# A change to a kernel

A Trainium2 kernel in Tile for eight cores. Each change is traced through the code before it is run; then its result is given, and at the end why.

## The inputs

From the reference program:

~~~python
kernel_name = 'mk_adaln_d1_jaxref_r8_6dfbe1'
~~~

The reference program's inputs, by name, type and shape, before any split over the cores:

~~~text
L0_attn_x: bfloat16 [4, 512, 128]
L0_attn_Wqkv: bfloat16 [384, 128]
L0_attn_bqkv: bfloat16 [384]
L0_attn_gq: bfloat16 [128]
L0_attn_gk: bfloat16 [128]
L0_attn_Wout: bfloat16 [128, 128]
L0_attn_bout: bfloat16 [128]
L0_attn_gout: bfloat16 [128]
L0_ffn_w_router: bfloat16 [8, 128]
L0_ffn_w_gate: bfloat16 [8, 256, 128]
L0_ffn_w_up: bfloat16 [8, 256, 128]
L0_ffn_w_down: bfloat16 [8, 128, 256]
L0_ffn_ln_gamma: bfloat16 [128]
L0_ffn_ln_beta: bfloat16 [128]
L0_c: bfloat16 [4, 128]
L0_wmod: bfloat16 [128, 768]
~~~

## The kernel

This version passes the check below.

~~~python
import numpy as np
import concourse.bass as bass
from concourse import mybir
from concourse.libnrt import (
    PhysicalAddress,
    get_dma_mask_from_physical,
    logical_to_physical_core_id,
)
from concourse.masks import make_identity
F32 = mybir.dt.float32
BF16 = mybir.dt.bfloat16
ACT = mybir.ActivationFunctionType
ALU = mybir.AluOpType
P = 128
GROUPS = [list(range(8))]
def input_shard_spec():
    return {
        "L0_attn_x": (("core_a", "core_b"), None, None),
        "L0_c": (("core_a", "core_b"), None),
    }
def _const_pack():
    eye = np.eye(P, dtype=np.float32)
    perm = np.concatenate([eye[:, 0::2], eye[:, 1::2]], axis=1)
    swap = np.concatenate([eye[:, 1::2], eye[:, 0::2]], axis=1)
    kd_head = (np.arange(P) % 64) // 4
    vd_head = np.arange(P) // 8
    mask = (kd_head[:, None] == vd_head[None, :]).astype(np.float32)
    mask16 = (kd_head[:, None] == np.arange(16)[None, :]).astype(np.float32)
    return np.concatenate([perm, swap, 0.5 * eye, mask, mask16], axis=1)
def _rope_angles():
    inv = 1.0 / (10000.0 ** (np.arange(0, 8, 2, dtype=np.float32) / 8.0))
    return np.outer(np.arange(512, dtype=np.float32), inv).astype(np.float32)
def _rope_k():
    f = _rope_angles()
    c, s = np.tile(np.cos(f), (1, 16)), np.tile(np.sin(f), (1, 16))
    t = np.concatenate([c, -s, s, c], axis=1)
    t = t.reshape(2, P, 2, 256).transpose(1, 0, 2, 3)
    return np.ascontiguousarray(t.reshape(P, 1024))
def _rope_q():
    f = _rope_angles()
    c, s = np.tile(np.cos(f), (1, 32)), np.tile(np.sin(f), (1, 32))
    s[:, :64] *= -1.0
    t = np.stack([c, s])
    t = t.reshape(2, 2, P, 2, P).transpose(1, 4, 0, 3, 2)
    return np.ascontiguousarray(t.reshape(2 * P, 512))
def kernel(tc, ins, outs):
    import ml_dtypes
    nc = tc.nc
    V, S, T, G, SP = nc.vector, nc.scalar, nc.tensor, nc.gpsimd, nc.sync
    bf = ml_dtypes.bfloat16
    cpack_d = nc.inline_tensor(_const_pack().astype(bf), name="cpack")
    ropek_d = nc.inline_tensor(_rope_k().astype(bf), name="ropek")
    ropeq_d = nc.inline_tensor(_rope_q().astype(bf), name="ropeq")
    x_d, out_d = ins["L0_attn_x"], outs[0]
    wqkv_d = ins["L0_attn_Wqkv"]
    bqkv_d = ins["L0_attn_bqkv"]
    def as_row(ap):
        return ap.rearrange("(o d) -> o d", o=1)
    def as_col(ap):
        return ap.rearrange("(p o) -> p o", o=1)
    with (
        tc.sbuf_pool(name="sb", bufs=1) as sb,
        tc.sbuf_pool(name="wk", bufs=3) as wk,
    ):
        def t_(shape, dt, name):
            return sb.tile(shape, dt, name=name)
        halfp = T.partition_id() % 2
        xs = t_([P, 4, P], BF16, "xs")
        ccol = t_([P, 1], BF16, "ccol")
        wmod = t_([P, 768], BF16, "wmod")
        wq = t_([P, 3, P], BF16, "wq")
        ident = t_([P, P], BF16, "ident")
        cp = t_([P, 528], BF16, "cp")
        perm, swap, ihalf = cp[:, 0:128], cp[:, 128:256], cp[:, 256:384]
        mask, mask16 = cp[:, 384:512], cp[:, 512:528]
        gkb = t_([P, P], BF16, "gkb")
        brow = t_([1, 256], BF16, "brow")
        cols = t_([P, 2], BF16, "cols")
        rows = t_([P, 4, P], BF16, "rows")
        wo = t_([P, P], BF16, "wo")
        wr = t_([8, P], BF16, "wr")
        ropek = t_([P, 4, 256], BF16, "ropek")
        ropeq = t_([P, 2, 256], BF16, "ropeq")
        x_o = t_([P, 2, P], BF16, "x_o")
        with nc.allow_non_contiguous_dma(reason="small vectors"):
            SP.dma_start(ccol[:], as_col(ins["L0_c"][0, :]))
            SP.dma_start(xs[:].rearrange("p (h t) d -> p h t d", h=2), x_d[0, :, :].rearrange("(h p t) d -> p h t d", h=2, p=P, t=2))
            G.dma_start(wmod[:], ins["L0_wmod"][:, :])
            make_identity(nc, ident[:])
            SP.dma_start(wq[:], wqkv_d[:, :].rearrange("(j c) d -> c j d", j=3))
            SP.dma_start(brow[:], as_row(bqkv_d[128:384]))
            SP.dma_start(gkb[:], as_row(ins["L0_attn_gk"][:]).to_broadcast([P, P]))
            SP.dma_start(cp[:], cpack_d[:, :])
            half = SP.partition_id() % 2
            SP.dma_start(ropek[:], ropek_d[:, :].rearrange("p (i c) -> p i c", i=4))
            G.dma_start(cols[:, 0:1], as_col(bqkv_d[0:128]))
            G.dma_start(cols[:, 1:2], as_col(ins["L0_attn_gq"][:]))
            SP.dma_start(ropeq[:], ropeq_d[bass.ds(half * 128, 128), :].rearrange("p (s c) -> p s c", s=2))
            SP.dma_start(x_o[:], x_d[0, bass.ds(half * 256, 256), :].rearrange("(p t) d -> p t d", t=2))
            G.dma_start(wo[:], ins["L0_attn_Wout"][:, :])
            for i, n in enumerate(["L0_attn_gout", "L0_attn_bout"]):
                G.dma_start(rows[:, i, :], as_row(ins[n][:]).to_broadcast([P, P]))
            G.dma_start(wr[:], ins["L0_ffn_w_router"][:, :])
            for i, n in enumerate(["L0_ffn_ln_gamma", "L0_ffn_ln_beta"]):
                G.dma_start(rows[:, 2 + i, :], as_row(ins[n][:]).to_broadcast([P, P]))
        epsc = t_([P, 3], F32, "epsc")
        V.memset(epsc[:, 0:1], 1e-5)
        V.memset(epsc[:, 1:2], 1.1920929e-07)
        V.memset(epsc[:, 2:3], 1.1920929e-07 * 1e-12)
        eps_ln, eps_rms, eps_q = epsc[:, 0:1], epsc[:, 1:2], epsc[:, 2:3]
        warm = t_([P, 3], F32, "warm")
        S.activation(warm[:, 0:1], eps_ln, ACT.Silu)
        wgT = t_([P, 1, 2048], BF16, "wgT")
        wuT = t_([P, 1, 2048], BF16, "wuT")
        SP.dma_start_transpose(wgT[:], ins["L0_ffn_w_gate"][:, :, :].rearrange("e f d -> (e f) d"))
        SP.dma_start_transpose(wuT[:], ins["L0_ffn_w_up"][:, :, :].rearrange("e f d -> (e f) d"))
        wdT = t_([P, 2, 1024], BF16, "wdT")
        SP.dma_start_transpose(wdT[:], ins["L0_ffn_w_down"][:, :, :].rearrange("e d f -> (e d) f"))
        onesf = t_([P, P], F32, "onesf")
        V.memset(onesf[:], 1.0)
        meanf = t_([P, P], F32, "meanf")
        V.memset(meanf[:], -1.0 / P)
        ones_row = t_([1, P], BF16, "ones_row")
        V.memset(ones_row[:], 1.0)
        ones_col = t_([P, 1], BF16, "ones_col")
        V.memset(ones_col[:], 1.0)
        gath = t_([P, 8, 256], BF16, "gath")
        V.memset(gath[:], 0.0)
        def rsqrt(out, in_, scale, eps):
            n = in_.shape[-1]
            sd = wk.tile([P, 4], F32, name="sd")
            S.activation(sd[:, 0:n], in_, ACT.Sqrt, scale=scale, bias=eps)
            V.reciprocal(out, sd[:, 0:n])
            return sd
        with tc.psum_pool(name="ps", bufs=2) as ps, tc.psum_pool(name="pk", bufs=4) as pkp:
            st = t_([P, 4, 6], F32, "st")
            mv = t_([P, 4, 2], F32, "mv")
            rs = t_([P, 4], F32, "rs")
            xn = t_([P, 4, P], BF16, "xn")
            hT = t_([P, 4, P], BF16, "hT")
            for h in range(2):
                for i in (2 * h, 2 * h + 1):
                    V.bn_stats(st[:, i, :], xs[:, i, :])
                for i in (2 * h, 2 * h + 1):
                    V.bn_aggr(mv[:, i, :], st[:, i, :])
                rsqrt(rs[:, 2 * h : 2 * h + 2], mv[:, 2 * h : 2 * h + 2, 1], 1.0, eps_ln)
            sc32 = t_([P, 1], F32, "sc32")
            S.activation(sc32[:], ccol[:, 0:1], ACT.Silu)
            sc2 = t_([P, 2], BF16, "sc2")
            V.tensor_copy(sc2[:, 0:1], sc32[:])
            V.tensor_tensor(sc2[:, 1:2], sc32[:], sc2[:, 0:1], op=ALU.subtract)
            pm = ps.tile([P, 4], F32, tag="a", name="pm")
            for j, blk in enumerate([0, 1, 3, 4]):
                for k in range(2):
                    T.matmul(pm[:, j : j + 1], lhsT=wmod[:, blk * 128 : blk * 128 + 128], rhs=sc2[:, k : k + 1], start=(k == 0), stop=(k == 1))
            mcol = t_([P, 4], F32, "mcol")
            V.tensor_copy(mcol[:], pm[:])
            mc1 = t_([P, 4], F32, "mc1")
            V.tensor_scalar(mc1[:], pm[:], 1.0, None, op0=ALU.add)
            sa, ca1, sb_, cb1 = mcol[:, 0:1], mc1[:, 1:2], mcol[:, 2:3], mc1[:, 3:4]
            wqT = t_([P, 256], BF16, "wqT")
            wkT = t_([P, 384], BF16, "wkT")
            pw = ps.tile([P, 512], F32, tag="a", name="pw")
            ev, od = ident[:, bass.ds(0, 64, step=2)], ident[:, bass.ds(1, 64, step=2)]
            for b, m in enumerate([ev, od]):
                T.matmul(pw[:, b * 64 : b * 64 + 64], lhsT=wq[:, 1, :], rhs=m, start=True, stop=True)
            T.matmul(pw[:, 128:256], lhsT=wq[:, 2, :], rhs=ident[:], start=True, stop=True)
            pw2 = ps.tile([P, 256], F32, tag="b", name="pw2")
            for b, m in enumerate([ev, od, od, ev]):
                T.matmul(pw2[:, b * 64 : 64 + b * 64], lhsT=wq[:, 0, :], rhs=m, start=True, stop=True)
            two = "p (two i) -> p two i"
            gk_p = gkb[:].rearrange("p (i two) -> p two i", two=2)
            S.activation(wkT[:, 0:128], pw[:, 0:128], ACT.Copy)
            S.activation(wkT[:, 256:384], pw[:, 128:256], ACT.Copy)
            V.tensor_tensor(wkT[:, 128:256].rearrange(two, two=2), pw[:, 0:128].rearrange(two, two=2), gk_p, op=ALU.mult)
            S.activation(wqT[:], pw2[:], ACT.Copy)
            brk = t_([1, 384], BF16, "brk")
            bk_p = brow[0:1, 0:128].rearrange("p (i two) -> p two i", two=2)
            G.tensor_copy(brk[0:1, 0:128].rearrange(two, two=2), bk_p)
            G.tensor_tensor(brk[0:1, 128:256].rearrange(two, two=2), bk_p, gk_p[0:1], op=ALU.mult)
            G.tensor_copy(brk[0:1, 256:384], brow[0:1, 128:256])
            pks = [pkp.tile([P, 384], F32, tag="k", name=f"pk{i}") for i in range(4)]
            for i in range(4):
                T.matmul(pks[i][:], lhsT=ones_row[:], rhs=brk[0:1, :], start=True, stop=False)
            ptr = ps.tile([P, 4, P], BF16, tag="a", name="ptr")
            for i in range(4):
                V.tensor_scalar(xn[:, i, :], xs[:, i, :], mv[:, i, 0:1], rs[:, i : i + 1], op0=ALU.subtract, op1=ALU.mult)
                T.transpose(ptr[:, i, :], xn[:, i, :], ident[:])
            S.activation(hT[:, 0:2, :], ptr[:, 0:2, :], ACT.Identity, bias=sa, scale=ca1)
            V.tensor_scalar(hT[:, 2:4, :], ptr[:, 2:4, :], ca1, sa, op0=ALU.mult, op1=ALU.add)
            pc = ps.tile([P, 4], F32, tag="b", name="pc")
            T.matmul(pc[:, 0:2], lhsT=perm, rhs=cols[:], start=True, stop=True)
            T.matmul(pc[:, 2:4], lhsT=swap, rhs=cols[:], start=True, stop=True)
            qc = t_([P, 4], F32, "qc")
            V.tensor_copy(qc[:], pc[:])
            ropeqg = t_([P, 2, 256], BF16, "ropeqg")
            for s in range(2):
                V.tensor_scalar(ropeqg[:, s, :], ropeq[:, s, :], qc[:, 2 * s + 1 : 2 * s + 2], None, op0=ALU.mult)
            kf = t_([P, 4, P], BF16, "kf")
            v1 = t_([P, 4, 129], BF16, "v1")
            V.memset(v1[:, :, 128:129], 1.0)
            ssq = t_([P, 4], F32, "ssq")
            junk = t_([P, P], BF16, "junk")
            rk = t_([P, 4], F32, "rk")
            prod = t_([P, 4, 256], BF16, "prod")
            su = t_([P, 4, P], BF16, "su")
            for i in range(4):
                T.matmul(pks[i][:], lhsT=hT[:, i, :], rhs=wkT[:], start=False, stop=True)
            pq = ps.tile([P, 2, 256], F32, tag="b", name="pq")
            hTf = hT[:].rearrange("p i c -> p (i c)")
            for s in range(2):
                T.matmul(pq[:, s, :], lhsT=wqT[:, s * 128 : s * 128 + 128], rhs=hTf[:, bass.ds(halfp * 256, 256)], start=True, stop=True)
            for i in range(4):
                S.activation(junk[:], pks[i][:, 0:128], ACT.Square, accum_out=ssq[:, i : i + 1])
                if i % 2 == 1:
                    rsqrt(rk[:, i - 1 : i + 1], ssq[:, i - 1 : i + 1], 1.0 / 128, eps_rms)
            for i in range(4):
                pv = prod[:, i, :].rearrange("p (s c) -> p s c", s=2)
                V.tensor_tensor(pv, pks[i][:, 128:256].unsqueeze(1).to_broadcast([P, 2, 128]), ropek[:, i, :].rearrange("p (s c) -> p s c", s=2), op=ALU.mult)
                S.activation(v1[:, i, 0:128], pks[i][:, 256:384], ACT.Copy)
                pr = prod[:, i, :].rearrange("p (s u c) -> p s u c", s=2, u=2)
                V.tensor_tensor(su[:, i, :].rearrange("p (s c) -> p s c", s=2), pr[:, :, 0, :], pr[:, :, 1, :], op=ALU.add)
                V.tensor_scalar(kf[:, i, :], su[:, i, :], 0.0, rk[:, i : i + 1], op0=ALU.max, op1=ALU.mult)
            qa = t_([P, 2, 256], BF16, "qa")
            for s in range(2):
                V.scalar_tensor_tensor(qa[:, s, :], pq[:, s, :], qc[:, 2 * s : 2 * s + 1], ropeqg[:, s, :], op0=ALU.add, op1=ALU.mult)
            sqq = t_([P, 256], BF16, "sqq")
            S.activation(sqq[:], pq[:, 0, :], ACT.Square, bias=qc[:, 0:1])
            qs = t_([P, 256], BF16, "qs")
            V.tensor_tensor(qs[:], qa[:, 0, :], qa[:, 1, :], op=ALU.add)
            qfT = t_([P, 256], BF16, "qfT")
            V.tensor_scalar(qfT[:], qs[:], 0.0, None, op0=ALU.max)
            pkv = ps.tile([P, 129], F32, tag="b", name="pkv")
            for i in range(4):
                T.matmul(pkv[:], lhsT=kf[:, i, :], rhs=v1[:, i, :], start=(i == 0), stop=(i == 3))
            pss = ps.tile([P, 2], F32, tag="a", name="pss")
            for i in range(2):
                T.matmul(pss[:, i : i + 1], lhsT=sqq[:, i * 128 : i * 128 + 128], rhs=ones_col[:], start=True, stop=True)
            eq = t_([P, 2], F32, "eq")
            S.activation(eq[:], pss[:], ACT.Sqrt, scale=1e-12 / 128, bias=eps_q)
            kvm = t_([P, 144], BF16, "kvm")
            V.tensor_scalar(kvm[:, 128:144], mask16, pkv[:, 128:129], None, op0=ALU.mult)
            V.tensor_tensor(kvm[:, 0:128], pkv[:, 0:128], mask, op=ALU.mult)
            pden = ps.tile([P, 2, 144], F32, tag="b", name="pden")
            for i in range(2):
                T.matmul(pden[:, i, :], lhsT=qfT[:, i * 128 : i * 128 + 128], rhs=kvm[:], start=True, stop=True)
            den = t_([P, 2, 16], F32, "den")
            V.tensor_tensor(den[:], pden[:, :, 128:144], eq[:].unsqueeze(2).to_broadcast([P, 2, 16]), op=ALU.add)
            rden = t_([P, 2, 16], F32, "rden")
            V.reciprocal(rden[:], den[:])
            at = t_([P, 2, P], BF16, "at")
            paT = ps.tile([P, 256], BF16, tag="a", name="paT")
            atT = t_([P, 256], BF16, "atT")
            for i in range(2):
                V.tensor_tensor(at[:, i, :].rearrange("p (h e) -> p h e", h=16), pden[:, i, 0:128].rearrange("p (h e) -> p h e", h=16), rden[:, i, :].unsqueeze(2).to_broadcast([P, 16, 8]), op=ALU.mult)
                T.transpose(paT[:, i * 128 : i * 128 + 128], at[:, i, :], ident[:])
            V.tensor_copy(atT[:], paT[:])
            pg = pkp.tile([P, 256], F32, tag="k", name="pg")
            for j, blk in enumerate([2, 5]):
                for k in range(2):
                    T.matmul(pg[:, j * 128 : j * 128 + 128], lhsT=sc2[:, k : k + 1].to_broadcast([P, P]), rhs=wmod[:, blk * 128 : blk * 128 + 128], start=(k == 0), stop=(k == 1))
            gm = t_([P, 256], F32, "gm")
            gs = t_([P, 256], F32, "gs")
            gab = t_([P, 256], F32, "gab")
            S.activation(gm[:], pg[:], ACT.Abs, scale=2.0)
            V.tensor_scalar(gs[:], pg[:], 0.0, -0.5, op0=ALU.is_ge, op1=ALU.add)
            V.scalar_tensor_tensor(gab[:, 0:128], gm[:, 0:128], 0.5, gs[:, 0:128], op0=ALU.max, op1=ALU.mult)
            gag = t_([P, P], F32, "gag")
            G.tensor_tensor(gag[:], gab[:, 0:128], rows[:, 0, :], op=ALU.mult)
            gagb = t_([1, P], F32, "gagb")
            G.tensor_tensor(gagb[:], rows[0:1, 1, :], gag[0:1, :], op=ALU.mult)
            bor = t_([1, 256], BF16, "bor")
            G.tensor_copy(bor[0:1, 0:128], rows[0:1, 1, :])
            G.tensor_copy(bor[0:1, 128:256], gagb[:])
            woT = t_([P, 256], BF16, "woT")
            pwo = pkp.tile([P, P], F32, tag="k", name="pwo")
            T.matmul(pwo[:], lhsT=wo[:], rhs=ident[:], start=True, stop=True)
            V.tensor_copy(woT[:, 0:128], pwo[:])
            V.tensor_tensor(woT[:, 128:256], pwo[:], gag[:], op=ALU.mult)
            pwr = pkp.tile([P, 8], F32, tag="k", name="pwr")
            T.matmul(pwr[:], lhsT=wr[:], rhs=ident[0:8, 0:8], start=True, stop=True)
            pgc = pkp.tile([P, 2], F32, tag="k", name="pgc")
            T.matmul(pgc[:, 0:1], lhsT=gag[0:1, :], rhs=onesf[0:1, 0:1], start=True, stop=True)
            T.matmul(pgc[:, 1:2], lhsT=gagb[0:1, :], rhs=onesf[0:1, 0:1], start=True, stop=True)
            gcol = t_([P, 2], F32, "gcol")
            V.tensor_copy(gcol[:], pgc[:])
            wrf = t_([P, 2, 8], F32, "wrf")
            V.tensor_scalar(wrf[:, 0, :], pwr[:], cb1, None, op0=ALU.mult)
            V.tensor_scalar(wrf[:, 1, :], pwr[:], sb_, None, op0=ALU.mult)
            pct = pkp.tile([P, 2, 8], F32, tag="k", name="pct")
            T.matmul(pct[:, 0, :], lhsT=meanf[:], rhs=wrf[:, 0, :], start=True, stop=True)
            T.matmul(pct[:, 1, :], lhsT=onesf[:], rhs=wrf[:, 1, :], start=True, stop=True)
            wrc = t_([P, 3, 8], F32, "wrc")
            V.tensor_tensor(wrc[:, 0, :], pct[:, 0, :], wrf[:, 0, :], op=ALU.add)
            cc12 = t_([P, 2, 8], F32, "cc12")
            V.tensor_copy(cc12[:, 0, :], pct[:, 1, :])
            G.tensor_scalar(wrc[:, 1, :], wrc[:, 0, :], gcol[:, 0:1], None, op0=ALU.mult)
            G.tensor_scalar(wrc[:, 2, :], wrc[:, 0, :], gcol[:, 1:2], None, op0=ALU.mult)
            wrh = t_([P, 2, 8], BF16, "wrh")
            wrl = t_([P, 2, 8], BF16, "wrl")
            G.tensor_copy(wrh[:], wrc[:, 0:2, :])
            G.tensor_tensor(wrl[:], wrc[:, 0:2, :], wrh[:], op=ALU.subtract)
            pc2 = pkp.tile([P, 2, 8], F32, tag="k", name="pc2")
            T.matmul(pc2[:, 0, :], lhsT=onesf[:], rhs=wrc[:, 2, :], start=True, stop=True)
            T.matmul(pc2[:, 1, :], lhsT=wo[:], rhs=wrh[:, 1, :], start=True, stop=False)
            T.matmul(pc2[:, 1, :], lhsT=wo[:], rhs=wrl[:, 1, :], start=False, stop=True)
            V.tensor_copy(cc12[:, 1, :], pc2[:, 0, :])
            woR = t_([P, 2, 8], BF16, "woR")
            V.tensor_copy(woR[:, 0, :], pc2[:, 1, :])
            V.tensor_tensor(woR[:, 1, :], pc2[:, 1, :], woR[:, 0, :], op=ALU.subtract)
            pxo = pkp.tile([P, 256], BF16, tag="k", name="pxo")
            for i in range(2):
                T.transpose(pxo[:, i * 128 : i * 128 + 128], x_o[:, i, :], ident[:])
            xoT = t_([P, 256], BF16, "xoT")
            S.activation(xoT[:], pxo[:], ACT.Copy)
            pxr = pkp.tile([P, 2, 8], F32, tag="k", name="pxr")
            for i in range(2):
                T.matmul(pxr[:, i, :], lhsT=xoT[:, i * 128 : i * 128 + 128], rhs=wrh[:, 0, :], start=True, stop=False)
                T.matmul(pxr[:, i, :], lhsT=xoT[:, i * 128 : i * 128 + 128], rhs=wrl[:, 0, :], start=False, stop=True)
            xr = t_([P, 2, 8], F32, "xr")
            V.tensor_copy(xr[:], pxr[:])
            po = [ps.tile([P, 256], F32, tag="b", name=f"po{i}") for i in range(2)]
            so = t_([P, 2], F32, "so")
            for i in range(2):
                T.matmul(po[i][:], lhsT=ones_row[:], rhs=bor[:], start=True, stop=False)
            for i in range(2):
                T.matmul(po[i][:], lhsT=atT[:, i * 128 : i * 128 + 128], rhs=woT[:], start=False, stop=True)
                S.activation(junk[:], po[i][:, 0:128], ACT.Square, accum_out=so[:, i : i + 1])
            ppr = ps.tile([P, 2, 8], F32, tag="a", name="ppr")
            for i in range(2):
                for k in range(2):
                    T.matmul(ppr[:, i, :], lhsT=atT[:, i * 128 : i * 128 + 128], rhs=woR[:, k, :], start=(k == 0), stop=(k == 1))
            rro = t_([P, 2], F32, "rro")
            rsqrt(rro[:], so[:], 1.0 / 128, eps_rms)
            lg = t_([P, 2, 8], F32, "lg")
            V.tensor_tensor(lg[:], ppr[:], cc12[:, 1:2, :].to_broadcast([P, 2, 8]), op=ALU.add)
            x2 = t_([P, 2, P], F32, "x2")
            st2 = t_([P, 2, 6], F32, "st2")
            mv2 = t_([P, 2, 2], F32, "mv2")
            for i in range(2):
                V.scalar_tensor_tensor(x2[:, i, :], po[i][:, 128:256], rro[:, i : i + 1], x_o[:, i, :], op0=ALU.mult, op1=ALU.add)
                V.bn_stats(st2[:, i, :], x2[:, i, :])
                V.bn_aggr(mv2[:, i, :], st2[:, i, :])
            rs2 = t_([P, 2], F32, "rs2")
            sd2 = rsqrt(rs2[:], mv2[:, :, 1], 1.0, eps_ln)
            S.activation(warm[:, 1:2], sd2[:, 0:1], ACT.Silu)
            for i in range(2):
                V.scalar_tensor_tensor(lg[:, i, :], lg[:, i, :], rro[:, i : i + 1], xr[:, i, :], op0=ALU.mult, op1=ALU.add)
            for i in range(2):
                V.scalar_tensor_tensor(lg[:, i, :], lg[:, i, :], rs2[:, i : i + 1], cc12[:, 0, :], op0=ALU.mult, op1=ALU.add)
            x2b = t_([P, 2, P], F32, "x2b")
            xh = t_([P, 2, P], BF16, "xh")
            ptr2 = ps.tile([P, 256], BF16, tag="a", name="ptr2")
            for i in range(2):
                V.tensor_scalar(xh[:, i, :], x2[:, i, :], mv2[:, i, 0:1], rs2[:, i : i + 1], op0=ALU.subtract, op1=ALU.mult)
                T.transpose(ptr2[:, i * 128 : i * 128 + 128], xh[:, i, :], ident[:])
            h2T = t_([P, 256], BF16, "h2T")
            V.tensor_scalar(h2T[:], ptr2[:], cb1, sb_, op0=ALU.mult, op1=ALU.add)
            G.tensor_copy(gath[:, 0, 0:16], x2[:, 0, 0:16])
            mx = t_([P, 2, 8], F32, "mx")
            sm = t_([P, 2, 1], F32, "sm")
            z = t_([P, 2, 8], F32, "z")
            th = t_([P, 2, 8], F32, "th")
            ge = t_([P, 2, 8], F32, "ge")
            rw = t_([P, 2, 8], BF16, "rw")
            for i in range(2):
                V.max(mx[:, i, :], lg[:, i, :])
            V.tensor_tensor(sm[:], mx[:, :, 0:1], mx[:, :, 1:2], op=ALU.add)
            V.scalar_tensor_tensor(z[:], lg[:], 2.0, sm[:].to_broadcast([P, 2, 8]), op0=ALU.mult, op1=ALU.subtract)
            S.activation(th[:], z[:], ACT.Tanh, scale=0.5)
            V.tensor_tensor(ge[:], lg[:], mx[:, :, 1:2].to_broadcast([P, 2, 8]), op=ALU.is_ge)
            V.scalar_tensor_tensor(rw[:], th[:], 1.0, ge[:], op0=ALU.add, op1=ALU.mult)
            V.scalar_tensor_tensor(gab[:, 128:256], gm[:, 128:256], 0.5, gs[:, 128:256], op0=ALU.max, op1=ALU.mult)
            gbg = t_([P, P], F32, "gbg")
            G.tensor_tensor(gbg[:], gab[:, 128:256], rows[:, 2, :], op=ALU.mult)
            gbb = t_([P, P], F32, "gbb")
            G.tensor_tensor(gbb[:], gab[:, 128:256], rows[:, 3, :], op=ALU.mult)
            for i in range(2):
                G.tensor_tensor(x2b[:, i, :], x2[:, i, :], gbb[:], op=ALU.add)
        with (
            tc.psum_pool(name="pe", bufs=2) as pe,
            tc.psum_pool(name="py", bufs=1) as py,
        ):
            ys = [py.tile([P, P], F32, name=f"y{i}") for i in range(2)]
            xsc = t_([P, 8, 256], BF16, "xsc")
            hh = t_([P, 8, 512], BF16, "hh")
            def gate(e):
                pg_ = pe.tile([P, 2, 256], F32, tag="g", name="pg_")
                for c in range(2):
                    T.matmul(pg_[:, c, :], lhsT=wgT[:, 0, (2 * e + c) * 128 : (2 * e + c) * 128 + 128], rhs=h2T[:], start=True, stop=True)
                sg = wk.tile([P, 512], BF16, name="sg")
                S.activation(sg[:], pg_[:], ACT.Silu)
                return sg
            def scale(q):
                prw = pe.tile([P, 2, 256], F32, tag="r", name="prw")
                for k in range(2):
                    for i in range(2):
                        T.matmul(prw[:, k, i * 128 : i * 128 + 128], lhsT=rw[:, i, 2 * q + k : 2 * q + k + 1].to_broadcast([P, P]), rhs=ihalf, start=True, stop=True)
                dst, h2b = xsc[:, 2 * q : 2 * q + 2, :], h2T[:].unsqueeze(1).to_broadcast([P, 2, 256])
                if q == 0:
                    V.tensor_tensor(dst, h2b, prw[:], op=ALU.mult)
                else:
                    rwb = wk.tile([P, 2, 256], BF16, name="rwb")
                    S.activation(rwb[:], prw[:], ACT.Copy)
                    (V if q == 1 else G).tensor_tensor(dst, h2b, rwb[:], op=ALU.mult)
            def up(e, sg):
                pu_ = pe.tile([P, 2, 256], F32, tag="u", name="pu_")
                for c in range(2):
                    T.matmul(pu_[:, c, :], lhsT=wuT[:, 0, (2 * e + c) * 128 : (2 * e + c) * 128 + 128], rhs=xsc[:, e, :], start=True, stop=True)
                V.tensor_tensor(hh[:, e, :], sg[:], pu_[:], op=ALU.mult)
            def down(e):
                for i in range(2):
                    for c in range(2):
                        T.matmul(ys[i][:], lhsT=hh[:, e, c * 256 + i * 128 : c * 256 + i * 128 + 128], rhs=wdT[:, c, e * 128 : e * 128 + 128], start=(e == 0 and c == 0), stop=(e == 7 and c == 1))
            sgs = {}
            for step in range(10):
                if step < 8:
                    sgs[step] = gate(step)
                    if step < 4:
                        scale(step)
                if 1 <= step < 9:
                    up(step - 1, sgs[step - 1])
                if step >= 2:
                    down(step - 2)
            S.activation(warm[:, 2:3], sgs[7][:, 0:1], ACT.Sqrt, scale=0.0, bias=eps_ln)
            sty = t_([P, 2, 6], F32, "sty")
            mvy = t_([P, 2, 2], F32, "mvy")
            yg = t_([P, 2, P], F32, "yg")
            rry = t_([P, 2], F32, "rry")
            mine = t_([P, 256], BF16, "mine")
            for i in range(2):
                V.bn_stats(sty[:, i, :], ys[i][:])
            for i in range(2):
                V.bn_aggr(mvy[:, i, :], sty[:, i, :])
            rsqrt(rry[:], mvy[:, :, 1], 1.0, eps_ln)
            for i in range(2):
                V.scalar_tensor_tensor(yg[:, i, :], ys[i][:], mvy[:, i, 0:1], gbg[:], op0=ALU.subtract, op1=ALU.mult)
            for i in range(2):
                V.scalar_tensor_tensor(mine[:, i * 128 : i * 128 + 128], yg[:, i, :], rry[:, i : i + 1], x2b[:, i, :], op0=ALU.mult, op1=ALU.add)
            with tc.collective(replica_groups=GROUPS, shared_outs=[gath[:]], sems=1) as cc:
                (recv,) = cc.sems
                for arm in tc.SwitchCoreId([mybir.EngineType.Pool], n=512):
                    rank = arm.logical % 8
                    base = arm.logical - rank
                    phys = [logical_to_physical_core_id(base + r, arm.node_id_4, trn_type="TRN2") for r in range(8)]
                    me = phys[rank]
                    if rank == 0:
                        cc.wait_entry_barrier(synchronizes=[gath[:]])
                        total = sum(bin(get_dma_mask_from_physical(p, me)).count("1") for p in phys[1:])
                        cc.wait_inc(recv, total, acquire=[gath[:]])
                    else:
                        pa = PhysicalAddress.from_phys(phys[0])
                        cc.remote_dma(gath[:, rank, :], mine[:], remote_sem=recv, pid=pa.pnc, routing_id=pa.rid, dma_engine_mask=get_dma_mask_from_physical(me, phys[0]))
            o_v = out_d[:, :, :].rearrange("b (h p t) d -> p (b h) (t d)", h=2, p=P, t=2)
            SP.dma_start(o_v[:, 0, :], mine[:])
            SP.dma_start(o_v[:, 1:8, :], gath[:, 1:8, :])
~~~

## The check

Each version is built for the chip and then run in the instruction-level simulator with its race detector on. The run must end, and the outputs must be finite and agree with the reference within bounds. A version can fail by a data race, a semaphore race, a deadlock, NaN or inf, wrong values, a read of memory that it has not written, or a refusal by the build. The simulator fills memory that was never written with NaN and refuses most reads of bytes that still belong to an earlier tile. Tile gives a tile its slot at its first write; tiles of one tag take their slots in the order in which the code first writes them, while other ready work may be reordered; a deadlock over slots is found when the kernel is built.

## Change 1, to the kernel above

~~~diff
--- before.py
+++ after.py
@@ -74,7 +74,7 @@
         perm, swap, ihalf = cp[:, 0:128], cp[:, 128:256], cp[:, 256:384]
         mask, mask16 = cp[:, 384:512], cp[:, 512:528]
         gkb = t_([P, P], BF16, "gkb")
-        brow = t_([1, 256], BF16, "brow")
+        brk = t_([1, 3, P], BF16, "brk")
         cols = t_([P, 2], BF16, "cols")
         rows = t_([P, 4, P], BF16, "rows")
         wo = t_([P, P], BF16, "wo")
@@ -88,16 +88,15 @@
             G.dma_start(wmod[:], ins["L0_wmod"][:, :])
             make_identity(nc, ident[:])
             SP.dma_start(wq[:], wqkv_d[:, :].rearrange("(j c) d -> c j d", j=3))
-            SP.dma_start(brow[:], as_row(bqkv_d[128:384]))
+            SP.dma_start(brk[0:1, 0:2, :], bqkv_d[128:384].rearrange("(o j c) -> o j c", o=1, j=2))
             SP.dma_start(gkb[:], as_row(ins["L0_attn_gk"][:]).to_broadcast([P, P]))
-            SP.dma_start(cp[:], cpack_d[:, :])
             half = SP.partition_id() % 2
             SP.dma_start(ropek[:], ropek_d[:, :].rearrange("p (i c) -> p i c", i=4))
-            G.dma_start(cols[:, 0:1], as_col(bqkv_d[0:128]))
-            G.dma_start(cols[:, 1:2], as_col(ins["L0_attn_gq"][:]))
+            SP.dma_start(cols[:, 0:1], as_col(bqkv_d[0:128]))
+            SP.dma_start(cols[:, 1:2], as_col(ins["L0_attn_gq"][:]))
             SP.dma_start(ropeq[:], ropeq_d[bass.ds(half * 128, 128), :].rearrange("p (s c) -> p s c", s=2))
             SP.dma_start(x_o[:], x_d[0, bass.ds(half * 256, 256), :].rearrange("(p t) d -> p t d", t=2))
-            G.dma_start(wo[:], ins["L0_attn_Wout"][:, :])
+            SP.dma_start(wo[:], ins["L0_attn_Wout"][:, :])
             for i, n in enumerate(["L0_attn_gout", "L0_attn_bout"]):
                 G.dma_start(rows[:, i, :], as_row(ins[n][:]).to_broadcast([P, P]))
             G.dma_start(wr[:], ins["L0_ffn_w_router"][:, :])
@@ -110,6 +109,7 @@
         eps_ln, eps_rms, eps_q = epsc[:, 0:1], epsc[:, 1:2], epsc[:, 2:3]
         warm = t_([P, 3], F32, "warm")
         S.activation(warm[:, 0:1], eps_ln, ACT.Silu)
+        S.dma_start(cp[:], cpack_d[:, :])
         wgT = t_([P, 1, 2048], BF16, "wgT")
         wuT = t_([P, 1, 2048], BF16, "wuT")
         SP.dma_start_transpose(wgT[:], ins["L0_ffn_w_gate"][:, :, :].rearrange("e f d -> (e f) d"))
@@ -154,48 +154,58 @@
                 for k in range(2):
                     T.matmul(pm[:, j : j + 1], lhsT=wmod[:, blk * 128 : blk * 128 + 128], rhs=sc2[:, k : k + 1], start=(k == 0), stop=(k == 1))
             mcol = t_([P, 4], F32, "mcol")
-            V.tensor_copy(mcol[:], pm[:])
+            S.activation(mcol[:], pm[:], ACT.Copy)
             mc1 = t_([P, 4], F32, "mc1")
-            V.tensor_scalar(mc1[:], pm[:], 1.0, None, op0=ALU.add)
+            G.tensor_scalar(mc1[:], mcol[:], 1.0, None, op0=ALU.add)
             sa, ca1, sb_, cb1 = mcol[:, 0:1], mc1[:, 1:2], mcol[:, 2:3], mc1[:, 3:4]
+            pg = pkp.tile([P, 256], F32, tag="k", name="pg")
+            for j, blk in enumerate([2, 5]):
+                for k in range(2):
+                    T.matmul(pg[:, j * 128 : j * 128 + 128], lhsT=sc2[:, k : k + 1].to_broadcast([P, P]), rhs=wmod[:, blk * 128 : blk * 128 + 128], start=(k == 0), stop=(k == 1))
+            gr = t_([P, 256], F32, "gr")
+            gm = t_([P, 256], F32, "gm")
+            gs = t_([P, 256], F32, "gs")
+            gab = t_([P, 256], F32, "gab")
+            S.activation(gr[:], pg[:], ACT.Copy)
+            S.activation(gm[:], pg[:], ACT.Abs, scale=2.0)
+            def gates(c):
+                G.tensor_scalar(gs[:, c], gr[:, c], 0.0, -0.5, op0=ALU.is_ge, op1=ALU.add)
+                G.tensor_scalar(gm[:, c], gm[:, c], 0.5, None, op0=ALU.max)
+                G.tensor_tensor(gab[:, c], gm[:, c], gs[:, c], op=ALU.mult)
+            gates(slice(0, 128))
+            gag = t_([P, P], F32, "gag")
+            G.tensor_tensor(gag[:], gab[:, 0:128], rows[:, 0, :], op=ALU.mult)
+            gagb = t_([1, P], F32, "gagb")
+            G.tensor_tensor(gagb[:], rows[0:1, 1, :], gag[0:1, :], op=ALU.mult)
+            bor = t_([1, 256], BF16, "bor")
+            G.tensor_copy(bor[0:1, 0:128], rows[0:1, 1, :])
+            G.tensor_copy(bor[0:1, 128:256], gagb[:])
             wqT = t_([P, 256], BF16, "wqT")
             wkT = t_([P, 384], BF16, "wkT")
-            pw = ps.tile([P, 512], F32, tag="a", name="pw")
+            pw = ps.tile([P, 256], F32, tag="a", name="pw")
             ev, od = ident[:, bass.ds(0, 64, step=2)], ident[:, bass.ds(1, 64, step=2)]
-            for b, m in enumerate([ev, od]):
-                T.matmul(pw[:, b * 64 : b * 64 + 64], lhsT=wq[:, 1, :], rhs=m, start=True, stop=True)
-            T.matmul(pw[:, 128:256], lhsT=wq[:, 2, :], rhs=ident[:], start=True, stop=True)
+            for b in range(2):
+                T.matmul(pw[:, b * 128 : b * 128 + 128], lhsT=wq[:, 1 + b, :], rhs=ident[:], start=True, stop=True)
             pw2 = ps.tile([P, 256], F32, tag="b", name="pw2")
             for b, m in enumerate([ev, od, od, ev]):
                 T.matmul(pw2[:, b * 64 : 64 + b * 64], lhsT=wq[:, 0, :], rhs=m, start=True, stop=True)
             two = "p (two i) -> p two i"
-            gk_p = gkb[:].rearrange("p (i two) -> p two i", two=2)
-            S.activation(wkT[:, 0:128], pw[:, 0:128], ACT.Copy)
-            S.activation(wkT[:, 256:384], pw[:, 128:256], ACT.Copy)
-            V.tensor_tensor(wkT[:, 128:256].rearrange(two, two=2), pw[:, 0:128].rearrange(two, two=2), gk_p, op=ALU.mult)
+            pair = "p (i two) -> p two i"
+            gk_p = gkb[:].rearrange(pair, two=2)
+            G.tensor_tensor(brk[0:1, 2, :].rearrange(two, two=2), brk[0:1, 0, :].rearrange(pair, two=2), gk_p[0:1], op=ALU.mult)
+            V.tensor_tensor(wkT[:, 128:256].rearrange(two, two=2), pw[:, 0:128].rearrange(pair, two=2), gk_p, op=ALU.mult)
+            S.activation(wkT[:].rearrange("p (j c) -> p j c", j=3)[:, 0:3:2, :], pw[:].rearrange("p (j c) -> p j c", j=2), ACT.Copy)
             S.activation(wqT[:], pw2[:], ACT.Copy)
-            brk = t_([1, 384], BF16, "brk")
-            bk_p = brow[0:1, 0:128].rearrange("p (i two) -> p two i", two=2)
-            G.tensor_copy(brk[0:1, 0:128].rearrange(two, two=2), bk_p)
-            G.tensor_tensor(brk[0:1, 128:256].rearrange(two, two=2), bk_p, gk_p[0:1], op=ALU.mult)
-            G.tensor_copy(brk[0:1, 256:384], brow[0:1, 128:256])
-            pks = [pkp.tile([P, 384], F32, tag="k", name=f"pk{i}") for i in range(4)]
-            for i in range(4):
-                T.matmul(pks[i][:], lhsT=ones_row[:], rhs=brk[0:1, :], start=True, stop=False)
-            ptr = ps.tile([P, 4, P], BF16, tag="a", name="ptr")
+            xbk = [pkp.tile([P, 4, P], F32, tag="k", name=f"pk{j}") for j in range(3)]
+            pkk, pkg, pvv = xbk
+            for t, j in ((pkg, 2), (pkk, 0), (pvv, 1)):
+                T.matmul(t[:], lhsT=ones_row[:], rhs=brk[0:1, j : j + 1, :].to_broadcast([1, 4, P]), start=True, stop=False)
+            ptr = [ps.tile([P, 2, P], BF16, tag="a", name=f"ptr{h}") for h in range(2)]
             for i in range(4):
                 V.tensor_scalar(xn[:, i, :], xs[:, i, :], mv[:, i, 0:1], rs[:, i : i + 1], op0=ALU.subtract, op1=ALU.mult)
-                T.transpose(ptr[:, i, :], xn[:, i, :], ident[:])
-            S.activation(hT[:, 0:2, :], ptr[:, 0:2, :], ACT.Identity, bias=sa, scale=ca1)
-            V.tensor_scalar(hT[:, 2:4, :], ptr[:, 2:4, :], ca1, sa, op0=ALU.mult, op1=ALU.add)
-            pc = ps.tile([P, 4], F32, tag="b", name="pc")
-            T.matmul(pc[:, 0:2], lhsT=perm, rhs=cols[:], start=True, stop=True)
-            T.matmul(pc[:, 2:4], lhsT=swap, rhs=cols[:], start=True, stop=True)
-            qc = t_([P, 4], F32, "qc")
-            V.tensor_copy(qc[:], pc[:])
-            ropeqg = t_([P, 2, 256], BF16, "ropeqg")
-            for s in range(2):
-                V.tensor_scalar(ropeqg[:, s, :], ropeq[:, s, :], qc[:, 2 * s + 1 : 2 * s + 2], None, op0=ALU.mult)
+                T.transpose(ptr[i // 2][:, i % 2, :], xn[:, i, :], ident[:])
+            S.activation(hT[:, 0:2, :], ptr[0][:], ACT.Identity, bias=sa, scale=ca1)
+            V.tensor_scalar(hT[:, 2:4, :], ptr[1][:], ca1, sa, op0=ALU.mult, op1=ALU.add)
             kf = t_([P, 4, P], BF16, "kf")
             v1 = t_([P, 4, 129], BF16, "v1")
             V.memset(v1[:, :, 128:129], 1.0)
@@ -204,32 +214,95 @@
             rk = t_([P, 4], F32, "rk")
             prod = t_([P, 4, 256], BF16, "prod")
             su = t_([P, 4, P], BF16, "su")
+            pq = [ps.tile([P, 256], F32, tag="b", name=f"pq{s}") for s in range(2)]
+            hTf = hT[:].rearrange("p i c -> p (i c)")
+            def proj(t, c, i):
+                T.matmul(t[:, i, :], lhsT=hT[:, i, :], rhs=wkT[:, c : c + 128], start=False, stop=(i == 3))
+            for h in range(2):
+                for i in (2 * h, 2 * h + 1):
+                    proj(pkg, 128, i)
+                for i in (2 * h, 2 * h + 1):
+                    proj(pkk, 0, i)
             for i in range(4):
-                T.matmul(pks[i][:], lhsT=hT[:, i, :], rhs=wkT[:], start=False, stop=True)
-            pq = ps.tile([P, 2, 256], F32, tag="b", name="pq")
-            hTf = hT[:].rearrange("p i c -> p (i c)")
+                proj(pvv, 256, i)
             for s in range(2):
-                T.matmul(pq[:, s, :], lhsT=wqT[:, s * 128 : s * 128 + 128], rhs=hTf[:, bass.ds(halfp * 256, 256)], start=True, stop=True)
-            for i in range(4):
-                S.activation(junk[:], pks[i][:, 0:128], ACT.Square, accum_out=ssq[:, i : i + 1])
-                if i % 2 == 1:
-                    rsqrt(rk[:, i - 1 : i + 1], ssq[:, i - 1 : i + 1], 1.0 / 128, eps_rms)
-            for i in range(4):
-                pv = prod[:, i, :].rearrange("p (s c) -> p s c", s=2)
-                V.tensor_tensor(pv, pks[i][:, 128:256].unsqueeze(1).to_broadcast([P, 2, 128]), ropek[:, i, :].rearrange("p (s c) -> p s c", s=2), op=ALU.mult)
-                S.activation(v1[:, i, 0:128], pks[i][:, 256:384], ACT.Copy)
-                pr = prod[:, i, :].rearrange("p (s u c) -> p s u c", s=2, u=2)
-                V.tensor_tensor(su[:, i, :].rearrange("p (s c) -> p s c", s=2), pr[:, :, 0, :], pr[:, :, 1, :], op=ALU.add)
-                V.tensor_scalar(kf[:, i, :], su[:, i, :], 0.0, rk[:, i : i + 1], op0=ALU.max, op1=ALU.mult)
+                T.matmul(pq[s][:], lhsT=wqT[:, s * 128 : s * 128 + 128], rhs=hTf[:, bass.ds(halfp * 256, 256)], start=True, stop=True)
+            for h in range(2):
+                i2 = slice(2 * h, 2 * h + 2)
+                V.tensor_tensor(prod[:, i2, :].rearrange("p i (s c) -> p i s c", s=2), pkg[:, i2, :].unsqueeze(2).to_broadcast([P, 2, 2, P]), ropek[:, i2, :].rearrange("p i (s c) -> p i s c", s=2), op=ALU.mult)
+                for i in (2 * h, 2 * h + 1):
+                    S.activation(junk[:], pkk[:, i, :], ACT.Square, accum_out=ssq[:, i : i + 1])
+                rsqrt(rk[:, i2], ssq[:, i2], 1.0 / 128, eps_rms)
+                pr = prod[:, i2, :].rearrange("p i (s u c) -> p (i s) u c", s=2, u=2)
+                V.tensor_tensor(su[:, i2, :].rearrange("p i (s c) -> p (i s) c", s=2), pr[:, :, 0, :], pr[:, :, 1, :], op=ALU.add)
+            for h in range(2):
+                for i in (2 * h, 2 * h + 1):
+                    V.tensor_scalar(kf[:, i, :], su[:, i, :], 0.0, rk[:, i : i + 1], op0=ALU.max, op1=ALU.mult)
+                S.activation(v1[:, 2 * h : 2 * h + 2, 0:128], pvv[:, 2 * h : 2 * h + 2, :], ACT.Copy)
+            pc = pkp.tile([P, 4], F32, tag="k", name="pc")
+            T.matmul(pc[:, 0:2], lhsT=perm, rhs=cols[:], start=True, stop=True)
+            T.matmul(pc[:, 2:4], lhsT=swap, rhs=cols[:], start=True, stop=True)
+            qc = t_([P, 4], F32, "qc")
+            S.activation(qc[:], pc[:], ACT.Copy)
+            ropeqg = t_([P, 2, 256], BF16, "ropeqg")
+            for s in range(2):
+                G.tensor_scalar(ropeqg[:, s, :], ropeq[:, s, :], qc[:, 2 * s + 1 : 2 * s + 2], None, op0=ALU.mult)
+            qe = t_([P, 2, 256], BF16, "qe")
+            for s in range(2):
+                S.activation(qe[:, s, :], pq[s][:], ACT.Identity, bias=qc[:, 2 * s : 2 * s + 1])
+            sqq = t_([P, 256], BF16, "sqq")
+            G.tensor_tensor(sqq[:], qe[:, 0, :], qe[:, 0, :], op=ALU.mult)
             qa = t_([P, 2, 256], BF16, "qa")
-            for s in range(2):
-                V.scalar_tensor_tensor(qa[:, s, :], pq[:, s, :], qc[:, 2 * s : 2 * s + 1], ropeqg[:, s, :], op0=ALU.add, op1=ALU.mult)
-            sqq = t_([P, 256], BF16, "sqq")
-            S.activation(sqq[:], pq[:, 0, :], ACT.Square, bias=qc[:, 0:1])
+            V.tensor_tensor(qa[:], qe[:], ropeqg[:], op=ALU.mult)
             qs = t_([P, 256], BF16, "qs")
             V.tensor_tensor(qs[:], qa[:, 0, :], qa[:, 1, :], op=ALU.add)
             qfT = t_([P, 256], BF16, "qfT")
             V.tensor_scalar(qfT[:], qs[:], 0.0, None, op0=ALU.max)
+            woT = t_([P, 256], BF16, "woT")
+            pwo = ps.tile([P, P], F32, tag="a", name="pwo")
+            T.matmul(pwo[:], lhsT=wo[:], rhs=ident[:], start=True, stop=True)
+            S.activation(woT[:, 0:128], pwo[:], ACT.Copy)
+            V.tensor_tensor(woT[:, 128:256], pwo[:], gag[:], op=ALU.mult)
+            pgc = pkp.tile([P, 16], F32, tag="k", name="pgc")
+            T.matmul(pgc[:, 0:1], lhsT=gag[0:1, :], rhs=onesf[0:1, 0:1], start=True, stop=True)
+            T.matmul(pgc[:, 1:2], lhsT=gagb[0:1, :], rhs=onesf[0:1, 0:1], start=True, stop=True)
+            T.matmul(pgc[:, 2:10], lhsT=wr[:], rhs=ident[0:8, 0:8], start=True, stop=True)
+            gcol = t_([P, 16], F32, "gcol")
+            S.activation(gcol[:, 0:10], pgc[:, 0:10], ACT.Copy)
+            wrf = t_([P, 2, 8], F32, "wrf")
+            G.tensor_scalar(wrf[:, 0, :], gcol[:, 2:10], cb1, None, op0=ALU.mult)
+            G.tensor_scalar(wrf[:, 1, :], gcol[:, 2:10], sb_, None, op0=ALU.mult)
+            pct = pkp.tile([P, 2, 8], F32, tag="k", name="pct")
+            T.matmul(pct[:, 0, :], lhsT=meanf[:], rhs=wrf[:, 0, :], start=True, stop=True)
+            T.matmul(pct[:, 1, :], lhsT=onesf[:], rhs=wrf[:, 1, :], start=True, stop=True)
+            cc1 = t_([P, 2, 8], F32, "cc1")
+            S.activation(cc1[:], pct[:], ACT.Copy)
+            wrc = t_([P, 3, 8], F32, "wrc")
+            G.tensor_tensor(wrc[:, 0, :], cc1[:, 0, :], wrf[:, 0, :], op=ALU.add)
+            G.tensor_scalar(wrc[:, 1, :], wrc[:, 0, :], gcol[:, 0:1], None, op0=ALU.mult)
+            G.tensor_scalar(wrc[:, 2, :], wrc[:, 0, :], gcol[:, 1:2], None, op0=ALU.mult)
+            wrh = t_([P, 2, 8], BF16, "wrh")
+            wrl = t_([P, 2, 8], BF16, "wrl")
+            G.tensor_copy(wrh[:], wrc[:, 0:2, :])
+            G.tensor_tensor(wrl[:], wrc[:, 0:2, :], wrh[:], op=ALU.subtract)
+            pxo = pkp.tile([P, 256], BF16, tag="k", name="pxo")
+            for i in range(2):
+                T.transpose(pxo[:, i * 128 : i * 128 + 128], x_o[:, i, :], ident[:])
+            xoT = t_([P, 256], BF16, "xoT")
+            S.activation(xoT[:], pxo[:], ACT.Copy)
+            pc2 = pkp.tile([P, 4, 8], F32, tag="k", name="pc2")
+            T.matmul(pc2[:, 0, :], lhsT=onesf[:], rhs=wrc[:, 2, :], start=True, stop=True)
+            T.matmul(pc2[:, 1, :], lhsT=wo[:], rhs=wrh[:, 1, :], start=True, stop=False)
+            T.matmul(pc2[:, 1, :], lhsT=wo[:], rhs=wrl[:, 1, :], start=False, stop=True)
+            for i in range(2):
+                T.matmul(pc2[:, 2 + i, :], lhsT=xoT[:, i * 128 : i * 128 + 128], rhs=wrh[:, 0, :], start=True, stop=False)
+                T.matmul(pc2[:, 2 + i, :], lhsT=xoT[:, i * 128 : i * 128 + 128], rhs=wrl[:, 0, :], start=False, stop=True)
+            rt = t_([P, 4, 8], F32, "rt")
+            S.activation(rt[:], pc2[:], ACT.Copy)
+            xr = rt[:, 2:4, :]
+            woR = t_([P, 2, 8], BF16, "woR")
+            G.tensor_copy(woR[:, 0, :], rt[:, 1, :])
+            G.tensor_tensor(woR[:, 1, :], rt[:, 1, :], woR[:, 0, :], op=ALU.subtract)
             pkv = ps.tile([P, 129], F32, tag="b", name="pkv")
             for i in range(4):
                 T.matmul(pkv[:], lhsT=kf[:, i, :], rhs=v1[:, i, :], start=(i == 0), stop=(i == 3))
@@ -255,70 +328,6 @@
                 V.tensor_tensor(at[:, i, :].rearrange("p (h e) -> p h e", h=16), pden[:, i, 0:128].rearrange("p (h e) -> p h e", h=16), rden[:, i, :].unsqueeze(2).to_broadcast([P, 16, 8]), op=ALU.mult)
                 T.transpose(paT[:, i * 128 : i * 128 + 128], at[:, i, :], ident[:])
             V.tensor_copy(atT[:], paT[:])
-            pg = pkp.tile([P, 256], F32, tag="k", name="pg")
-            for j, blk in enumerate([2, 5]):
-                for k in range(2):
-                    T.matmul(pg[:, j * 128 : j * 128 + 128], lhsT=sc2[:, k : k + 1].to_broadcast([P, P]), rhs=wmod[:, blk * 128 : blk * 128 + 128], start=(k == 0), stop=(k == 1))
-            gm = t_([P, 256], F32, "gm")
-            gs = t_([P, 256], F32, "gs")
-            gab = t_([P, 256], F32, "gab")
-            S.activation(gm[:], pg[:], ACT.Abs, scale=2.0)
-            V.tensor_scalar(gs[:], pg[:], 0.0, -0.5, op0=ALU.is_ge, op1=ALU.add)
-            V.scalar_tensor_tensor(gab[:, 0:128], gm[:, 0:128], 0.5, gs[:, 0:128], op0=ALU.max, op1=ALU.mult)
-            gag = t_([P, P], F32, "gag")
-            G.tensor_tensor(gag[:], gab[:, 0:128], rows[:, 0, :], op=ALU.mult)
-            gagb = t_([1, P], F32, "gagb")
-            G.tensor_tensor(gagb[:], rows[0:1, 1, :], gag[0:1, :], op=ALU.mult)
-            bor = t_([1, 256], BF16, "bor")
-            G.tensor_copy(bor[0:1, 0:128], rows[0:1, 1, :])
-            G.tensor_copy(bor[0:1, 128:256], gagb[:])
-            woT = t_([P, 256], BF16, "woT")
-            pwo = pkp.tile([P, P], F32, tag="k", name="pwo")
-            T.matmul(pwo[:], lhsT=wo[:], rhs=ident[:], start=True, stop=True)
-            V.tensor_copy(woT[:, 0:128], pwo[:])
-            V.tensor_tensor(woT[:, 128:256], pwo[:], gag[:], op=ALU.mult)
-            pwr = pkp.tile([P, 8], F32, tag="k", name="pwr")
-            T.matmul(pwr[:], lhsT=wr[:], rhs=ident[0:8, 0:8], start=True, stop=True)
-            pgc = pkp.tile([P, 2], F32, tag="k", name="pgc")
-            T.matmul(pgc[:, 0:1], lhsT=gag[0:1, :], rhs=onesf[0:1, 0:1], start=True, stop=True)
-            T.matmul(pgc[:, 1:2], lhsT=gagb[0:1, :], rhs=onesf[0:1, 0:1], start=True, stop=True)
-            gcol = t_([P, 2], F32, "gcol")
-            V.tensor_copy(gcol[:], pgc[:])
-            wrf = t_([P, 2, 8], F32, "wrf")
-            V.tensor_scalar(wrf[:, 0, :], pwr[:], cb1, None, op0=ALU.mult)
-            V.tensor_scalar(wrf[:, 1, :], pwr[:], sb_, None, op0=ALU.mult)
-            pct = pkp.tile([P, 2, 8], F32, tag="k", name="pct")
-            T.matmul(pct[:, 0, :], lhsT=meanf[:], rhs=wrf[:, 0, :], start=True, stop=True)
-            T.matmul(pct[:, 1, :], lhsT=onesf[:], rhs=wrf[:, 1, :], start=True, stop=True)
-            wrc = t_([P, 3, 8], F32, "wrc")
-            V.tensor_tensor(wrc[:, 0, :], pct[:, 0, :], wrf[:, 0, :], op=ALU.add)
-            cc12 = t_([P, 2, 8], F32, "cc12")
-            V.tensor_copy(cc12[:, 0, :], pct[:, 1, :])
-            G.tensor_scalar(wrc[:, 1, :], wrc[:, 0, :], gcol[:, 0:1], None, op0=ALU.mult)
-            G.tensor_scalar(wrc[:, 2, :], wrc[:, 0, :], gcol[:, 1:2], None, op0=ALU.mult)
-            wrh = t_([P, 2, 8], BF16, "wrh")
-            wrl = t_([P, 2, 8], BF16, "wrl")
-            G.tensor_copy(wrh[:], wrc[:, 0:2, :])
-            G.tensor_tensor(wrl[:], wrc[:, 0:2, :], wrh[:], op=ALU.subtract)
-            pc2 = pkp.tile([P, 2, 8], F32, tag="k", name="pc2")
-            T.matmul(pc2[:, 0, :], lhsT=onesf[:], rhs=wrc[:, 2, :], start=True, stop=True)
-            T.matmul(pc2[:, 1, :], lhsT=wo[:], rhs=wrh[:, 1, :], start=True, stop=False)
-            T.matmul(pc2[:, 1, :], lhsT=wo[:], rhs=wrl[:, 1, :], start=False, stop=True)
-            V.tensor_copy(cc12[:, 1, :], pc2[:, 0, :])
-            woR = t_([P, 2, 8], BF16, "woR")
-            V.tensor_copy(woR[:, 0, :], pc2[:, 1, :])
-            V.tensor_tensor(woR[:, 1, :], pc2[:, 1, :], woR[:, 0, :], op=ALU.subtract)
-            pxo = pkp.tile([P, 256], BF16, tag="k", name="pxo")
-            for i in range(2):
-                T.transpose(pxo[:, i * 128 : i * 128 + 128], x_o[:, i, :], ident[:])
-            xoT = t_([P, 256], BF16, "xoT")
-            S.activation(xoT[:], pxo[:], ACT.Copy)
-            pxr = pkp.tile([P, 2, 8], F32, tag="k", name="pxr")
-            for i in range(2):
-                T.matmul(pxr[:, i, :], lhsT=xoT[:, i * 128 : i * 128 + 128], rhs=wrh[:, 0, :], start=True, stop=False)
-                T.matmul(pxr[:, i, :], lhsT=xoT[:, i * 128 : i * 128 + 128], rhs=wrl[:, 0, :], start=False, stop=True)
-            xr = t_([P, 2, 8], F32, "xr")
-            V.tensor_copy(xr[:], pxr[:])
             po = [ps.tile([P, 256], F32, tag="b", name=f"po{i}") for i in range(2)]
             so = t_([P, 2], F32, "so")
             for i in range(2):
@@ -333,7 +342,7 @@
             rro = t_([P, 2], F32, "rro")
             rsqrt(rro[:], so[:], 1.0 / 128, eps_rms)
             lg = t_([P, 2, 8], F32, "lg")
-            V.tensor_tensor(lg[:], ppr[:], cc12[:, 1:2, :].to_broadcast([P, 2, 8]), op=ALU.add)
+            V.tensor_tensor(lg[:], ppr[:], rt[:, 0:1, :].to_broadcast([P, 2, 8]), op=ALU.add)
             x2 = t_([P, 2, P], F32, "x2")
             st2 = t_([P, 2, 6], F32, "st2")
             mv2 = t_([P, 2, 2], F32, "mv2")
@@ -347,7 +356,7 @@
             for i in range(2):
                 V.scalar_tensor_tensor(lg[:, i, :], lg[:, i, :], rro[:, i : i + 1], xr[:, i, :], op0=ALU.mult, op1=ALU.add)
             for i in range(2):
-                V.scalar_tensor_tensor(lg[:, i, :], lg[:, i, :], rs2[:, i : i + 1], cc12[:, 0, :], op0=ALU.mult, op1=ALU.add)
+                V.scalar_tensor_tensor(lg[:, i, :], lg[:, i, :], rs2[:, i : i + 1], cc1[:, 1, :], op0=ALU.mult, op1=ALU.add)
             x2b = t_([P, 2, P], F32, "x2b")
             xh = t_([P, 2, P], BF16, "xh")
             ptr2 = ps.tile([P, 256], BF16, tag="a", name="ptr2")
@@ -370,7 +379,7 @@
             S.activation(th[:], z[:], ACT.Tanh, scale=0.5)
             V.tensor_tensor(ge[:], lg[:], mx[:, :, 1:2].to_broadcast([P, 2, 8]), op=ALU.is_ge)
             V.scalar_tensor_tensor(rw[:], th[:], 1.0, ge[:], op0=ALU.add, op1=ALU.mult)
-            V.scalar_tensor_tensor(gab[:, 128:256], gm[:, 128:256], 0.5, gs[:, 128:256], op0=ALU.max, op1=ALU.mult)
+            gates(slice(128, 256))
             gbg = t_([P, P], F32, "gbg")
             G.tensor_tensor(gbg[:], gab[:, 128:256], rows[:, 2, :], op=ALU.mult)
             gbb = t_([P, P], F32, "gbb")
~~~

### Trace

1. Hunks in order.
 - `brow` becomes `brk` [1,3,P]. The k and v biases load straight into rows 0 and 1.
 - `cols` and `wo` move to the SP queue, and `cp` moves to the ACT queue after the first Silu.
 - `mcol` is copied by ScalarE, and `mc1` is made by GpSimd from `mcol`.
 - The gate block moves up (`pg` first on tag k, new `gr`, helper `gates`).
 - `pw` shrinks to 256 columns, and `wkT` is filled by one strided copy plus one multiply.
 - Four `pks` tiles become three [P,4,P] tiles `pkk`, `pkg`, `pvv`; `ptr` becomes two tiles.
 - The k/q section is rewritten with `proj`, `qe` and two `pq` tiles. `pc` moves to tag k and `pwo` to tag a.
 - The router constants move up: `pwr` merges into `pgc`, `pxr` into `pc2`, `cc12` into `cc1` and `rt`.
 - Late readers switch to `rt` and `cc1`; the second gate half calls `gates`.

2. Bias row. `bqkv_d[128:384]` viewed as [1,2,128] fills `brk[0:1, 0:2, :]`: row 0 is k, row 1 is v. GpSimd writes row 2 from row 0 times `gk_p[0:1]`, reading pairs (i two) and writing (two i). Three matmuls then read rows 2, 0 and 1. Every row has a writer before its read, so this closes.

3. Weight layout. `pw` columns 0..127 hold the transposed k weight unpermuted, 128..255 the v weight. VectorE writes `wkT[:, 128:256]`: input read as `pair`, output as `two`, so output t*64+i takes input 2i+t, matching bias row 2 and the earlier even/odd order. ScalarE writes j = 0 and 2 of `wkT` through `0:3:2`, two blocks for two blocks of `pw`. Does the unpermuted k block matter? Only `ACT.Square` with `accum_out` reads `pkk`, and a sum of squares ignores column order. Correct.

4. Accumulation. Each of `pkg`, `pkk`, `pvv` is 4*128 fp32 = 2048 bytes, exactly one bank. The bias matmul has 512 columns, `start=True`, and writes the whole bank, so all bits are set. Then `proj` with `start=False` adds i = 0 (0..127), i = 1 (128..255), i = 3 (384..511). No other `start=True` enters that bank before its release. Only i = 3 carries `stop`; the Trainium skill's PSUM page says that `last_mm` behaves as flag 0, so columns 0..383 hold complete sums. All `proj` calls precede the reads in code, and each block is fully accumulated by its one `proj` call.

5. Tag k slots, four banks. First writes: `pg`, `pkg`, `pkk`, `pvv` fill them. `pc` takes `pg`'s slot after `gr` and `gm` read it, both earlier lines. `pgc` can follow `pkg`'s last read (`prod`), `pct` follows `pkk`, `pxo` follows `pvv` (`v1`), and `pc2` can follow `pc` (`qc`) or `pgc` (`gcol`). Each release stands above the first write that needs it.

6. Tags a and b, two slots each. Tag a: `pm`, `pw`, `ptr0`, `ptr1`, `pwo`, `pss`, `paT`, `ppr`, `ptr2`. `ptr0` can follow `mcol`; `ptr1` can follow the `wkT` reads; `pwo` can follow `hT[:, 0:2]`; `pss` can follow the other half; `paT` can follow both `woT` writes, hence `gag`, made earlier, or `eq`, the only reader of `pss`. Tag b: `pw2`, `pq0`, `pq1`, `pkv`, `pden`, `po0`, `po1`. `pq1` needs `wqT`; `pkv` can follow `qe` s=0, which needs `qc` from `pc` on tag k; `pden` needs `qe` s=1; `po0` and `po1` need `kvm` and `at`. Code order satisfies every wait, so no cycle. Four plus four banks fill the eight.

7. Could the merged `pc2` lose a partial sum? Group 1 starts with `wrh[:, 1]`, then adds `wrl[:, 1]`; group 2's start clears the bank's bits. If group 2 started between them, group 1 would overwrite. Code order finishes each group before the next starts, and tile writes by TensorE keep queue order in one bank of one tile, as in `pc2`; matmuls complete in program order. Data of finished groups survive, since only bits are cleared. Groups 2 and 3 behave the same, as do the three single matmuls in `pgc`.

8. GpSimd operands. `mc1` reads `mcol`; `gates` reads `gr`, `gm`; `ropeqg` reads `ropeq`, `qc`; `sqq` reads `qe`; `wrf` reads `gcol`; `wrc` reads `cc1`, `wrf`; `woR` reads `rt`. All are SBUF. The in-place `gm` max is same index to same index. Compare, max and add ops on fp32 SBUF raise no memory rule.

9. Shapes in the k section. `pkg[:, i2, :].unsqueeze(2)` broadcasts to [P,2,2,128], three free dims, which fits the three 3-D patterns named for tensor_tensor in the Trainium skill's scalar-operands page. The other operands have at most as many. `pr` merges i (step 256) with s (step 128, two of them) into one dim of 4, which is exact; `su` merges 128 with 64. `kf` uses `rk` after both halves exist in code order.

10. Names and bytes. `gcol[:, 0:10]` is written from `pgc[:, 0:10]`, all written: 0, 1, then 2..9. `gcol` 10..15 is never read. `rt` row 0 replaces `cc12[:, 1]`, `cc1` row 1 replaces `cc12[:, 0]`, `rt[:, 2:4]` is `xr`: pairings match. No reader of `brow`, `pks`, `cc12`, `pwr` or `pxr` remains. `gates(slice(128, 256))` precedes `gbg`.

11. Values. (q+b) is now rounded to BF16 in `qe` before the rope product and the square, a relative step near 0.4 percent at most on data whose product was already BF16. `qa` and `sqq` keep their formulas; `sa`, `ca1` and gates are unchanged.

12. DMA. `cp` on ACT is a plain contiguous copy beside SP transposes; the Trainium skill says that a transpose next to ordinary DMAs needs nothing. The collective tail is untouched.

13. Weighing: the riskiest new access is the per-column accumulation in `pkg` with one `stop`, closed by the whole-bank `start=True` write before it; next is the grouped `pc2`, closed by queue order. No fault was found, so a pass is the forecast, with residual doubt about builder checks on the strided slice and the rounding of `qe`.

Verdict before the run: it passes the check (chance of passing: 83 in 100).

### Result

The version passed the check.

## Why change 1 passed

A near version read memory that it had not written, or went out of bounds:

~~~text
concourse.bass_interp.WorkerFailure: Worker process crashed during simulation: 1 (exit code 1), 2 (exit code 1), 3 (exit code 1), 4 (exit code 1), 5 (exit code 1), 6 (exit code 1), 7 (exit code 1), 8 (exit code 1)
Worker 1 raised RuntimeError: Attempt to read data for psum tensor pgc_327 (id: 14) accessed memory that's potentially conflicting with
- pk2_243 (line 199, id: 7)
(The other workers' errors are in this exception's `raised`, and on stderr.)
~~~

From that version to this one:

~~~diff
--- before.py
+++ after.py
@@ -267,10 +267,10 @@
             T.matmul(pgc[:, 0:1], lhsT=gag[0:1, :], rhs=onesf[0:1, 0:1], start=True, stop=True)
             T.matmul(pgc[:, 1:2], lhsT=gagb[0:1, :], rhs=onesf[0:1, 0:1], start=True, stop=True)
-            T.matmul(pgc[:, 8:16], lhsT=wr[:], rhs=ident[0:8, 0:8], start=True, stop=True)
+            T.matmul(pgc[:, 2:10], lhsT=wr[:], rhs=ident[0:8, 0:8], start=True, stop=True)
             gcol = t_([P, 16], F32, "gcol")
-            S.activation(gcol[:], pgc[:], ACT.Copy)
+            S.activation(gcol[:, 0:10], pgc[:, 0:10], ACT.Copy)
             wrf = t_([P, 2, 8], F32, "wrf")
-            G.tensor_scalar(wrf[:, 0, :], gcol[:, 8:16], cb1, None, op0=ALU.mult)
-            G.tensor_scalar(wrf[:, 1, :], gcol[:, 8:16], sb_, None, op0=ALU.mult)
+            G.tensor_scalar(wrf[:, 0, :], gcol[:, 2:10], cb1, None, op0=ALU.mult)
+            G.tensor_scalar(wrf[:, 1, :], gcol[:, 2:10], sb_, None, op0=ALU.mult)
             pct = pkp.tile([P, 2, 8], F32, tag="k", name="pct")
             T.matmul(pct[:, 0, :], lhsT=meanf[:], rhs=wrf[:, 0, :], start=True, stop=True)
~~~

The place most easily broken is the merged `pgc` tile. It is [P, 16], but three matmuls write only columns 0, 1 and 2 to 9. The copy `S.activation(gcol[:, 0:10], pgc[:, 0:10], ACT.Copy)` reads exactly those ten, and both `wrf` lines take `gcol[:, 2:10]`. Columns 10 to 15 have no reader.

The near version put the router block at `pgc[:, 8:16]` and copied all of `pgc[:]`. Columns 2 to 7, six of them, had no writer under that name. `pgc` reuses a tag "k" bank, and the message names `pk2`, which is `pvv`, as the tile whose bytes the read met. The rule comes from the message and the check: most reads of bytes that still belong to an earlier tile are refused, even where nothing uses the values. The copied columns 2 to 7 of `gcol` fed nothing.

The rest holds as well. Each of the three [P, 4, P] tiles fills one 2048-byte bank, and its bias matmul with `start=True` writes all 512 columns before any `proj` adds to it. This agrees with the Trainium skill's PSUM page.

On a chip. No chip run of this version is shown, and a pass in the simulator leaves that open.

The trace in hindsight. The forecast was right. Step 10 decided it: it counted `pgc` columns 0, 1 and 2 to 9 as written and found `gcol` 10 to 15 unread. Step 13 ranked the `pkg` accumulation and `pc2` as riskiest and left this read out, though a near run failed there.

Step 5 gave slot pairs by guess: "`pgc` can follow `pkg`'s last read" and "`pxo` follows `pvv`". In the near run `pgc` lay over `pk2`, which is `pvv`. No message prints this version's slots, and the step's conclusion of no cycle stands.

Step 4's list of `proj` blocks leaves out i = 2 (256..383), which is accumulated like the others. The pass settles, for the simulator, step 13's doubts about the strided slice and the rounding of `qe`.

To carry over. When several small PSUM results are merged into one tile, list the columns that its matmuls write and compare them with every read of the whole tile: a gap still holds the NaN fill or an earlier tile's bytes, even if its copied values are never used.
